# A change to a kernel

A Trainium2 kernel in Tile. Each change is traced through the code before it is run; then its result is given, and at the end why.

## The inputs

The reference program's inputs, by name, type and shape:

~~~text
L0_attn_a_x: float32 [2, 1024, 512]
L0_attn_a_w_in: float32 [2560, 512]
L0_attn_a_w_out: float32 [512, 512]
L0_attn_b_Wq1: float32 [512, 512]
L0_attn_b_Wq2: float32 [512, 512]
L0_attn_b_Wk: float32 [512, 512]
L0_attn_b_Wv: float32 [512, 512]
L0_attn_b_Wlam: float32 [512, 16]
L0_attn_b_Wo: float32 [512, 512]
L0_ffn_w_gate_up: float32 [4096, 512]
L0_ffn_w_proj: float32 [512, 2048]
~~~

## The kernel

This version passes the check below.

~~~python
import math
from contextlib import ExitStack
import concourse.bass as bass
import concourse.tile as tile
from concourse import mybir
from concourse.bass import ts
from concourse.masks import make_identity
from concourse._compat import with_exitstack
F32 = mybir.dt.float32
F32R = mybir.dt.float32r
BF = mybir.dt.bfloat16
AF = mybir.ActivationFunctionType
ALU = mybir.AluOpType
AX = mybir.AxisListType
P = 128
D = 512
NKC = D // P
NT = 2048
NTT = NT // P
SEQ = 1024
BLK = 512
TPB = BLK // P
NBLK = NT // BLK
HD = 32
CHUNK = 64
CPB = BLK // CHUNK
FF = 2048
NF = FF // P
LN_EPS = 1e-5
RMS_EPS = 1.1920928955078125e-07
A_MIN, A_MAX = 0.6, 0.9995
PREFIX_MIN = 1e-6
TERNARY_CUT = 0.501953125
SCALE_MIN = 1e-8
MASKED = -1e30
@with_exitstack
def kernel_body(
    ctx: ExitStack,
    tc: tile.TileContext,
    x: bass.AP,
    w_in_t: bass.AP,
    w_out_t: bass.AP,
    wq1: bass.AP,
    wq2: bass.AP,
    wk: bass.AP,
    wv: bass.AP,
    wlam: bass.AP,
    wo: bass.AP,
    w_gu: bass.AP,
    w_pt: bass.AP,
    out: bass.AP,
):
    nc = tc.nc
    const = ctx.enter_context(tc.tile_pool(name="const", bufs=1))
    xpool = ctx.enter_context(tc.tile_pool(name="xres", bufs=1))
    ps_pools = []
    def open_psum(s, name):
        ps_pools.append((
            s.enter_context(tc.tile_pool(name=f"ps_big_{name}", bufs=2, space=bass.MemoryType.PSUM)),
            s.enter_context(tc.tile_pool(name=f"ps_bank_{name}", bufs=4, space=bass.MemoryType.PSUM)),
        ))
    def big(name):
        return ps_pools[-1][0].tile([P, 2, BLK], F32, tag="big", name=name)
    def bank(name):
        return ps_pools[-1][1].tile([P, BLK], F32, tag="bank", name=name)
    xres = [xpool.tile([P, D], F32, tag=f"x{i}", name=f"x{i}") for i in range(NTT)]
    def load_x(lo, hi):
        for i in range(lo, hi):
            nc.sync.dma_start(out=xres[i], in_=x[ts(i, P), :])
    load_x(0, TPB)
    ident = const.tile([P, P], F32, name="ident")
    make_identity(nc, ident)
    ident16 = const.tile([P, P], BF, name="ident16")
    make_identity(nc, ident16)
    groupmean = const.tile([P, P], BF, name="groupmean")
    nc.vector.memset(groupmean, 0.0)
    for i in range(2):
        nc.vector.memset(groupmean[ts(i, 64), ts(i, 64)], 1.0 / 64)
    ffmean = const.tile([P, 1], F32, name="ffmean")
    nc.vector.memset(ffmean, 1.0 / FF)
    two = const.tile([P, 1], F32, name="two")
    nc.vector.memset(two, 2.0)
    ln_eps = const.tile([P, 1], F32, name="ln_eps")
    nc.vector.memset(ln_eps, LN_EPS)
    rms_eps = const.tile([P, 1], F32, name="rms_eps")
    nc.vector.memset(rms_eps, RMS_EPS)
    def layernorm_stats(pool, tiles, name):
        n = len(tiles)
        mv = pool.tile([P, n, 2], F32, tag="ln_mv", name=f"mv_{name}")
        for j, i in enumerate(tiles):
            st = pool.tile([P, 6], F32, tag="ln_st", name=f"st_{name}_{j}")
            nc.vector.bn_stats(st, xres[i])
            nc.vector.bn_aggr(mv[:, j, :], st)
        rstd = pool.tile([P, n], F32, tag="ln_rstd", name=f"rstd_{name}")
        nc.scalar.activation(rstd, mv[:, :, 1], AF.Sqrt, bias=ln_eps)
        nc.vector.reciprocal(rstd, rstd)
        return mv, rstd
    def normal_transposed(pool, i, j, mv, rstd, name, psum=bank):
        xn = pool.tile([P, D], F32, tag="xn", name=f"xn_{name}")
        nc.vector.tensor_scalar(
            xn, xres[i], mv[:, j, 0:1], rstd[:, j : j + 1], ALU.subtract, ALU.mult
        )
        pt = psum(f"xnt_{name}")
        for c in range(NKC):
            nc.tensor.transpose(pt[:, ts(c, P)], xn[:, ts(c, P)], ident)
        return pt.rearrange("p (c t) -> p c t", c=NKC)
    kept = ctx.enter_context(tc.tile_pool(name="kept", bufs=1, space=bass.MemoryType.DRAM))
    w_kept = [kept.tile([P, 3, D], F32R, tag=f"wk{f}", name=f"w_kept{f}") for f in range(NF)]
    def ternary_chunk(pool, f):
        w32 = pool.tile([P, 3, D], F32, tag="w32", name=f"w32_{f}")
        for e, src in enumerate((
            w_gu[f].rearrange("p c n -> p (c n)"),
            w_gu[NF + f].rearrange("p c n -> p (c n)"),
            w_pt[ts(f, P), :],
        )):
            nc.sync.dma_start(out=w32[:, e, :], in_=src)
        mag = pool.tile([P, 3, D], BF, tag="mag", name=f"mag{f}")
        nc.scalar.activation(mag, w32, AF.Abs)
        sign = pool.tile([P, 3, D], BF, tag="sign", name=f"sign{f}")
        nc.scalar.sign(sign, w32)
        scale = pool.tile([P, 3, D], BF, tag="scale", name=f"scale{f}")
        for e in range(3):
            pm = bank(f"pm{f}_{e}")
            nc.tensor.matmul(pm, groupmean, mag[:, e, :], start=True, stop=True)
            nc.scalar.copy(scale[:, e, :], pm)
        nc.vector.tensor_scalar(scale, scale, SCALE_MIN, None, ALU.max)
        one = pool.tile([P, 3, D], BF, tag="one", name=f"one{f}", bufs=1)
        nc.vector.scalar_tensor_tensor(one, scale, TERNARY_CUT, mag, ALU.mult, ALU.is_lt)
        nc.vector.tensor_sub(scale, scale, mag)
        nc.vector.tensor_add(scale, scale, mag)
        nc.vector.tensor_mul(scale, scale, one)
        nc.vector.tensor_mul(scale, scale, sign)
        w = pool.tile([P, 3, D], F32R, tag="w", name=f"w_made{f}", bufs=1)
        nc.scalar.copy(w, scale)
        nc.sync.dma_start(out=w_kept[f].bitcast(F32), in_=w.bitcast(F32))
    with ExitStack() as s:
        open_psum(s, "a")
        wa = s.enter_context(tc.tile_pool(name="wa", bufs=1))
        ap_ = s.enter_context(tc.tile_pool(name="a_act", bufs=2))
        tp = s.enter_context(tc.tile_pool(name="ternary", bufs=2))
        w_sec = []
        for i in range(5):
            w = wa.tile([P, NKC, D], F32, tag=f"w_in{i}", name=f"w_in{i}")
            nc.sync.dma_start(
                out=w, in_=w_in_t[:, ts(i, D)].rearrange("(c p) n -> p c n", p=P)
            )
            w_sec.append(w)
        w_q, w_k, w_v, w_a, w_g = w_sec
        load_x(TPB, 2 * TPB)
        w_out = wa.tile([P, NKC, D], F32, name="w_out")
        nc.sync.dma_start(out=w_out, in_=w_out_t.rearrange("(c p) n -> p c n", p=P))
        load_x(2 * TPB, NTT)
        headmean = wa.tile([P, NKC, 16], F32, name="headmean")
        nc.gpsimd.memset(headmean, 1.0 / HD)
        for base, sign in ((0, 1), (HD - 1, -1)):
            nc.gpsimd.affine_select(
                out=headmean, in_=headmean, compare_op=ALU.is_ge, fill=0.0, base=base,
                pattern=[[sign * P, NKC], [-sign * HD, 16]], channel_multiplier=sign,
            )
        headrow = wa.tile([16, NKC, P], F32, name="headrow")
        nc.gpsimd.memset(headrow, 1.0)
        for base, sign in ((0, 1), (HD - 1, -1)):
            nc.gpsimd.affine_select(
                out=headrow, in_=headrow, compare_op=ALU.is_ge, fill=0.0, base=base,
                pattern=[[sign * P, NKC], [sign, P]], channel_multiplier=-sign * HD,
            )
        goes_on = wa.tile([P, BLK], F32, name="goes_on")
        nc.gpsimd.memset(goes_on, 1.0)
        nc.gpsimd.memset(goes_on[:, 0:BLK:CHUNK], 0.0)
        a_start = []
        for i in range(2):
            z = wa.tile([P, BLK], F32, name=f"a_start{i}")
            nc.gpsimd.memset(z, 0.0)
            a_start.append(z)
        def a_input(t):
            tiles = range(t * TPB, (t + 1) * TPB)
            mv, rstd = layernorm_stats(ap_, tiles, f"a{t}")
            xt = ap_.tile([P, NKC, BLK], F32, tag="xt", name=f"a_xt{t}")
            for j, i in enumerate(tiles):
                pt = normal_transposed(ap_, i, j, mv, rstd, f"a{i}")
                nc.scalar.copy(xt[:, :, ts(j, P)], pt)
            return xt
        def project(po, w, c, xt):
            for k in range(NKC):
                nc.tensor.matmul(
                    po, w[:, k, ts(c, P)], xt[:, k, :], start=(k == 0), stop=(k == NKC - 1)
                )
        quantised = [range(0, 1), range(1, 6), range(6, 11), range(11, NF)]
        before = [None] * NKC
        xt = a_input(0)
        for t in range(NBLK):
            q = ap_.tile([P, NKC, BLK], F32, tag="q", name=f"q{t}", bufs=1)
            pss = bank(f"pss{t}")
            for c in range(NKC):
                pq = bank(f"pq{t}_{c}")
                project(pq, w_q, c, xt)
                nc.scalar.copy(q[:, c, :], pq)
                sq = ap_.tile([P, BLK], F32, tag="sq", name=f"sq{t}_{c}")
                nc.scalar.square(sq, pq)
                nc.tensor.matmul(
                    pss[:16, :], headmean[:, c, :], sq, start=(c == 0), stop=(c == NKC - 1)
                )
            rq = ap_.tile([16, BLK], F32, tag="rq", name=f"rq{t}")
            nc.scalar.activation(rq, pss[:16, :], AF.Sqrt, bias=rms_eps[:16])
            nc.vector.reciprocal(rq, rq)
            for f in quantised[t]:
                ternary_chunk(tp, f)
            yt = ap_.tile([P, NKC, BLK], F32, tag="yt", name=f"yt{t}", bufs=1)
            for c in range(NKC):
                n = f"{t}_{c}"
                kv, ag = big(f"kv{n}"), big(f"ag{n}")
                project(kv[:, 0, :], w_k, c, xt)
                project(kv[:, 1, :], w_v, c, xt)
                project(ag[:, 0, :], w_a, c, xt)
                project(ag[:, 1, :], w_g, c, xt)
                u = ap_.tile([P, BLK], F32, tag="u", name=f"u{n}")
                nc.scalar.activation(u, kv[:, 0, :], AF.Tanh)
                v = ap_.tile([P, BLK], F32, tag="v", name=f"v{n}")
                nc.scalar.copy(v, kv[:, 1, :])
                a = ap_.tile([P, BLK], F32, tag="a", name=f"a{n}")
                nc.scalar.activation(a, ag[:, 0, :], AF.Sigmoid, bias=two)
                gate = ap_.tile([P, BLK], F32, tag="gate", name=f"gate{n}")
                nc.scalar.activation(gate, ag[:, 1, :], AF.Sigmoid)
                nc.gpsimd.tensor_mul(u, u, v)
                nc.vector.tensor_scalar(a, a, A_MIN, A_MAX, ALU.max, ALU.min)
                start = a_start[c % 2]
                nc.vector.tensor_copy(start[:, 0:BLK:CHUNK], a[:, 0:BLK:CHUNK])
                nc.vector.memset(a[:, 0:BLK:CHUNK], 0.0)
                prefix = ap_.tile([P, BLK], F32, tag="prefix", name=f"prefix{n}")
                nc.vector.tensor_tensor_scan(prefix, a, start, 0.0, ALU.mult, ALU.add)
                inv = ap_.tile([P, BLK], F32, tag="inv", name=f"inv{n}")
                nc.vector.tensor_scalar(inv, prefix, PREFIX_MIN, None, ALU.max)
                nc.vector.reciprocal(inv, inv)
                nc.gpsimd.tensor_mul(u, u, inv)
                acc = ap_.tile([P, BLK], F32, tag="acc", name=f"acc{n}")
                nc.vector.tensor_tensor_scan(acc, goes_on, u, 0.0, ALU.mult, ALU.add)
                state = ap_.tile([P, CPB + 1], F32, tag=f"state{c}", name=f"state{n}")
                if t % (SEQ // BLK) == 0:
                    nc.vector.memset(state[:, 0:1], 0.0)
                else:
                    nc.vector.tensor_copy(state[:, 0:1], before[c][:, CPB : CPB + 1])
                nc.vector.tensor_tensor_scan(
                    state[:, 1 : CPB + 1],
                    acc[:, CHUNK - 1 : BLK : CHUNK],
                    prefix[:, CHUNK - 1 : BLK : CHUNK],
                    state[:, 0:1],
                    ALU.add,
                    ALU.mult,
                )
                before[c] = state
                nc.vector.tensor_tensor(
                    acc.rearrange("p (n i) -> p n i", i=CHUNK),
                    acc.rearrange("p (n i) -> p n i", i=CHUNK),
                    state[:, 0:CPB].unsqueeze(2).to_broadcast([P, CPB, CHUNK]),
                    ALU.add,
                )
                nc.gpsimd.tensor_mul(acc, acc, prefix)
                pr = bank(f"pr{n}")
                nc.tensor.matmul(pr, headrow[:, c, :], rq, start=True, stop=True)
                qn = ap_.tile([P, BLK], F32, tag="qn", name=f"qn{n}")
                nc.vector.tensor_mul(qn, pr, q[:, c, :])
                nc.vector.tensor_mul(acc, acc, qn)
                nc.gpsimd.tensor_sub(acc, acc, v)
                nc.vector.tensor_mul(acc, acc, gate)
                nc.gpsimd.tensor_add(yt[:, c, :], acc, v)
            if t + 1 < NBLK:
                xt = a_input(t + 1)
            for j in range(TPB):
                po = bank(f"a_out{t}_{j}")
                for k in range(NKC):
                    nc.tensor.matmul(
                        po, yt[:, k, ts(j, P)], w_out[:, k, :],
                        start=(k == 0), stop=(k == NKC - 1),
                    )
                xi = xres[t * TPB + j]
                nc.vector.tensor_add(xi, xi, po)
    rings = []
    def ring(name):
        return rings[-1].tile([P, BLK], F32, tag="ring", name=name)
    def feed_forward(which, store):
        with ExitStack() as s:
            wqp = s.enter_context(tc.tile_pool(name=f"wq{which}", bufs=1))
            ws = [wqp.tile([P, 3, D], F32R, tag=f"w{f}", name=f"w{which}_{f}") for f in range(NF)]
            fp = s.enter_context(tc.tile_pool(name=f"ff{which}", bufs=2))
            rings.append(
                s.enter_context(
                    tc.tile_pool(name=f"ff_ring{which}", bufs=4, space=bass.MemoryType.PSUM)
                )
            )
            ps_out = s.enter_context(
                tc.tile_pool(name=f"ff_out{which}", bufs=1, space=bass.MemoryType.PSUM)
            )
            def ff_input(t):
                tiles = range(t * TPB, (t + 1) * TPB)
                mv, rstd = layernorm_stats(fp, tiles, f"f{which}_{t}")
                xs = fp.tile([P, 2, NKC, BLK], F32R, tag="xs", name=f"xs{which}_{t}")
                for j, i in enumerate(tiles):
                    n = f"f{which}_{i}"
                    pt = normal_transposed(fp, i, j, mv, rstd, n, ring)
                    hi, lo = (xs[:, e, :, ts(j, P)] for e in range(2))
                    nc.scalar.copy(hi, pt)
                    nc.vector.tensor_sub(lo, pt, hi.bitcast(F32))
                return xs
            def gate_up(t, f, xs, ssq):
                n = f"{which}_{t}_{f}"
                pg, pu = ring(f"g{n}"), ring(f"u{n}")
                for part, po in enumerate((pg, pu)):
                    for k in range(NKC):
                        for e in range(2):
                            nc.tensor.matmul(
                                po, ws[f][:, part, ts(k, P)], xs[:, e, k, :],
                                start=(k == 0 and e == 0), stop=(k == NKC - 1 and e == 1),
                            )
                h = fp.tile([P, BLK], F32, tag="h", name=f"h{n}")
                nc.scalar.activation(h, pg, AF.Silu)
                nc.vector.tensor_mul(h, h, pu)
                hp = fp.tile([P, 2, BLK], F32R, tag="hs", name=f"hs{n}", bufs=3)
                nc.scalar.copy(hp[:, 0, :], h)
                nc.vector.tensor_sub(hp[:, 1, :], h, hp[:, 0, :].bitcast(F32))
                if f == 0:
                    nc.scalar.square(ssq, h)
                else:
                    sq = fp.tile([P, BLK], F32, tag="sq", name=f"sq{n}")
                    nc.scalar.square(sq, h)
                    nc.gpsimd.tensor_add(ssq, ssq, sq)
                return hp
            def down(f, hp, po):
                for j in range(TPB):
                    for e in range(2):
                        nc.tensor.matmul(
                            po[j], hp[:, e, ts(j, P)], ws[f][:, 2, :],
                            start=(f == 0 and e == 0), stop=(f == NF - 1 and e == 1),
                        )
            def finish_block(t, ssq, po):
                pm = ring(f"msq{which}_{t}")
                for j in range(TPB):
                    nc.tensor.matmul(
                        pm[:, j : j + 1], ssq[:, ts(j, P)], ffmean, start=True, stop=True
                    )
                inv = fp.tile([P, TPB], F32, tag="inv", name=f"inv{which}_{t}")
                nc.scalar.activation(inv, pm[:, :TPB], AF.Sqrt, bias=rms_eps)
                nc.vector.reciprocal(inv, inv)
                for j in range(TPB):
                    i = t * TPB + j
                    nc.vector.scalar_tensor_tensor(
                        xres[i], po[j], inv[:, j : j + 1], xres[i], ALU.mult, ALU.add
                    )
                    if store:
                        nc.sync.dma_start(out=out[ts(i, P), :], in_=xres[i])
            for f in range(NF):
                nc.sync.dma_start(out=ws[f].bitcast(F32), in_=w_kept[f].bitcast(F32))
            xs = ff_input(0)
            waiting = []
            def down_one():
                t, f, hp, po, ssq = waiting.pop(0)
                down(f, hp, po)
                if f == NF - 1:
                    finish_block(t, ssq, po)
            for t in range(NBLK):
                ssq = fp.tile([P, BLK], F32, tag="ssq", name=f"ssq{which}_{t}")
                po = [
                    ps_out.tile([P, BLK], F32, tag=f"out{j}", name=f"f_out{which}_{t}_{j}")
                    for j in range(TPB)
                ]
                for f in range(NF):
                    hp = gate_up(t, f, xs, ssq)
                    if waiting:
                        down_one()
                    waiting.append((t, f, hp, po, ssq))
                    if f == NF // 2 and t + 1 < NBLK:
                        xs_next = ff_input(t + 1)
                xs = xs_next
            while waiting:
                down_one()
            rings.pop()
    feed_forward(0, False)
    NQ = SEQ // P
    NG = 4
    NH = 16
    QB = BLK // P
    HV = HD + 1
    with ExitStack() as s:
        b1 = s.enter_context(tc.tile_pool(name="b_one", bufs=1))
        b2 = s.enter_context(tc.tile_pool(name="b_two", bufs=2))
        ps_ring = s.enter_context(
            tc.tile_pool(name="b_ring", bufs=7, space=bass.MemoryType.PSUM)
        )
        ps_y = s.enter_context(tc.tile_pool(name="b_y", bufs=1, space=bass.MemoryType.PSUM))
        kd = s.enter_context(tc.tile_pool(name="b_dram", bufs=2, space=bass.MemoryType.DRAM))
        def ring_bank(name, dtype=F32):
            return ps_ring.tile(
                [P, BLK if dtype == F32 else 2 * BLK], dtype, tag="ring", name=name
            )
        causal = b1.tile([P, P], F32, name="causal")
        nc.gpsimd.memset(causal, 0.0)
        nc.gpsimd.affine_select(
            out=causal, in_=causal, compare_op=ALU.is_ge, fill=MASKED, base=0,
            pattern=[[-1, P]], channel_multiplier=1,
        )
        ones = b1.tile([P, P], BF, name="ones")
        nc.gpsimd.memset(ones, 1.0)
        head_of = b1.tile([32 + NH, NKC, P], F32, name="head_of")
        nc.gpsimd.memset(head_of, 0.0)
        for base in (0, 32):
            nc.gpsimd.affine_select(
                out=head_of, in_=head_of, compare_op=ALU.not_equal, fill=1.0, base=base,
                pattern=[[8, 2], [1, 2], [2, 4], [0, HD]], channel_multiplier=-1,
            )
        rows_of = [slice(0, NH), slice(32, 32 + NH)]
        maxima = []
        for i in range(4):
            m = b1.tile([P, QB, P], BF, name=f"maxima{i}")
            nc.gpsimd.memset(m, 0.0)
            maxima.append(m)
        w_l = b1.tile([P, NKC, NH], F32, name="w_l")
        nc.sync.dma_start(out=w_l, in_=wlam.rearrange("(c p) n -> p c n", p=P))
        val = b1.tile([P, NQ, NH + 1, HV], F32, name="val")
        nc.gpsimd.memset(val[:, :, :, HD:HV], 1.0)
        nc.gpsimd.memset(val[:, :, NH, 0:HD], 0.0)
        pairs = [
            (b, g, p, par)
            for b in range(NT // SEQ) for g in range(NG) for p in range(2) for par in range(2)
        ]
        stats, xts, scratch, stacks, nmax, lams, totals, shares = {}, {}, {}, {}, {}, {}, {}, {}
        def load_weights(b, g):
            w = b2.tile([P, NKC, D], F32, tag="w", name=f"w_qk{b}_{g}")
            src = wq1 if g < 2 else wq2
            nc.sync.dma_start(
                out=w[:, :, 0:256],
                in_=src[:, ts(g % 2, 256)].rearrange("(c p) n -> p c n", p=P),
            )
            nc.sync.dma_start(
                out=w[:, :, 256:384], in_=wk[:, ts(g, P)].rearrange("(c p) n -> p c n", p=P)
            )
            return w
        def normal_stats(b):
            stats[b] = layernorm_stats(b2, range(b * NQ, (b + 1) * NQ), f"b{b}")
            xts[b] = b1.tile([P, NKC, SEQ], F32, tag="xt", name=f"b_xt{b}")
        def normalise(b, j):
            i = b * NQ + j
            pt = normal_transposed(b2, i, j, *stats[b], f"b{i}", ring_bank)
            nc.scalar.copy(xts[b][:, :, ts(j, P)], pt)
        def values(b, w_v):
            xt = xts[b]
            for j in range(NQ):
                pv = ring_bank(f"pv{b}_{j}")
                for k in range(NKC):
                    nc.tensor.matmul(
                        pv, xt[:, k, ts(j, P)], w_v[:, k, :], start=(k == 0), stop=(k == NKC - 1)
                    )
                nc.vector.tensor_copy(
                    val[:, j, 0:NH, 0:HD], pv.rearrange("p (h d) -> p h d", d=HD)
                )
        def load_values(b):
            w_v = b2.tile([P, NKC, D], F32, tag="w", name=f"w_v{b}")
            nc.sync.dma_start(out=w_v, in_=wv.rearrange("(c p) n -> p c n", p=P))
            return w_v
        def lambdas(b):
            lam = b1.tile([32 + NH, SEQ], F32, tag="lam", name=f"lam{b}")
            for e in range(2):
                po = ring_bank(f"pl{b}_{e}")
                for k in range(NKC):
                    nc.tensor.matmul(
                        po[rows_of[1]], w_l[:, k, :], xts[b][:, k, ts(e, BLK)],
                        start=(k == 0), stop=(k == NKC - 1),
                    )
                nc.scalar.activation(lam[rows_of[1], ts(e, BLK)], po[rows_of[1]], AF.Sigmoid)
            lams[b] = lam
        def project(b, g, kind, e, w):
            n = f"{b}_{g}_{kind}"
            po = ring_bank(f"pq{n}_{e}")
            for k in range(NKC):
                nc.tensor.matmul(
                    po, w[:, k, ts(kind, P)], xts[b][:, k, ts(e, BLK)],
                    start=(k == 0), stop=(k == NKC - 1),
                )
            parts = b2.tile([P, 2, BLK], F32R, tag="parts", name=f"parts{n}_{e}")
            hi, lo = parts[:, 0, :], parts[:, 1, :]
            if kind == 2:
                nc.scalar.copy(hi, po)
                nc.vector.tensor_sub(lo, po, hi.bitcast(F32))
            else:
                scale = 1.0 / math.sqrt(HD)
                nc.scalar.mul(hi, po, scale)
                nc.vector.scalar_tensor_tensor(
                    lo, po, scale, hi.bitcast(F32), ALU.mult, ALU.subtract
                )
            if e == 0:
                scratch[b, g, kind] = kd.tile([4, 2, HD, SEQ], F32, tag=f"sc{kind}", name=f"sc{n}")
            sc = scratch[b, g, kind]
            for r in range(2):
                for i in range(4):
                    nc.sync.dma_start(
                        out=sc[i, r, :, ts(e, BLK)], in_=parts[ts(i, HD), r, :].bitcast(F32)
                    )
        def load_stack(b, g, kind, i):
            n = f"{b}_{g}_{kind}_{i}"
            sc = scratch[b, g, kind]
            if kind == 2:
                st = b2.tile([P, SEQ], F32R, tag="ks", name=f"ks{n}", bufs=4)
                for r in range(4):
                    nc.sync.dma_start(out=st[ts(r, HD)].bitcast(F32), in_=sc[i, r // 2])
            else:
                st = b2.tile([P, SEQ], F32R, tag="qs", name=f"qs{n}", bufs=6)
                for r in range(2):
                    nc.sync.dma_start(
                        out=st[ts(r, 2 * HD)].bitcast(F32),
                        in_=sc[i].rearrange("e d n -> (e d) n"),
                    )
            stacks[b, g, kind, i] = st
        def load_stacks(pair):
            b, g, p, par = pair
            for e in range(2):
                if par == 0:
                    load_stack(b, g, 2, 2 * p + e)
                load_stack(b, g, par, 2 * p + e)
        def operands(pair, e):
            b, g, p, par = pair
            i = 2 * p + e
            return stacks[b, g, 2, i], stacks[b, g, par, i], 4 * g + i
        def name(pair):
            return "_".join(map(str, pair))
        max_banks = [
            [(0, 0, 128, (0, 1)), (1, 0, 256, (0, 1)), (2, 0, 384, (0,)), (2, 0, 384, (1,))],
            [(j, 0, 512, (e,)) for j in (3, 4) for e in range(2)],
            [(4, 512, 128, (0, 1)), (5, 0, 512, (0,)), (5, 0, 512, (1,))],
            [(5, 512, 256, (0, 1)), (6, 0, 512, (0,)), (6, 0, 512, (1,))],
            [(6, 512, 384, (0,)), (6, 512, 384, (1,)), (7, 0, 512, (0,))],
            [(7, 0, 512, (1,)), (7, 512, 512, (0,)), (7, 512, 512, (1,))],
        ]
        def maxima_step(pair, step):
            if step == 0:
                nmax[pair] = b2.tile([P, 2, NQ, 2], F32, tag="nmax", name=f"nmax{name(pair)}")
            for i, (j, first, nk, heads) in enumerate(max_banks[step]):
                po = ring_bank(f"s{name(pair)}_{step}_{i}")[:, : len(heads) * nk]
                po = po.rearrange("p (e n) -> p e n", n=nk)
                for x, e in enumerate(heads):
                    ks, qs, _ = operands(pair, e)
                    nc.tensor.matmul(
                        po[:, x, :], qs[:, ts(j, P)], ks[:, first : first + nk],
                        start=True, stop=True,
                    )
                if first + nk == (j + 1) * P:
                    diagonal = po[:, :, nk - P :]
                    nc.vector.tensor_tensor(
                        diagonal, diagonal,
                        causal.unsqueeze(1).to_broadcast([P, len(heads), P]), ALU.add,
                    )
                nc.vector.tensor_reduce(
                    nmax[pair][:, first // BLK, j, heads[0] : heads[-1] + 1], po,
                    AX.X, ALU.max, negate=True,
                )
        turned = {}
        n_maxima = [0]
        def split_maxima(pair, half):
            m = maxima[n_maxima[0] % 4]
            n_maxima[0] += 1
            src = nmax[pair][:, 0, ts(half, QB), :]
            if half:
                nc.vector.tensor_tensor(src, src, nmax[pair][:, 1, ts(half, QB), :], ALU.min)
            part = m.rearrange("p j (d e r) -> p j d e r", d=2, e=2)
            rest = b2.tile([P, QB, 2], F32, tag="mrest", name=f"mrest{name(pair)}_{half}")
            nc.gpsimd.tensor_copy(part[:, :, 0, :, 0], src)
            nc.gpsimd.tensor_sub(rest, src, part[:, :, 0, :, 0])
            nc.gpsimd.tensor_copy(part[:, :, 0, :, 1], rest)
            nc.gpsimd.tensor_sub(part[:, :, 0, :, 2], rest, part[:, :, 0, :, 1])
            nc.gpsimd.tensor_copy(part[:, :, 1, :, 0:3], part[:, :, 0, :, 0:3])
            turned[pair, half] = m
        def turn_maxima(pair, half):
            m = turned[pair, half]
            po = ring_bank(f"mt{name(pair)}_{half}", BF)[:, 0:BLK]
            for j in range(QB):
                nc.tensor.transpose(po[:, ts(j, P)], m[:, j, :], ident16)
            mt = b2.tile([P, BLK], BF, tag="mt", name=f"mt_s{name(pair)}_{half}", bufs=4)
            nc.vector.tensor_copy(mt, po)
            turned[pair, half] = mt
        units = [(qb, kb) for qb in range(2) for kb in range((qb + 1) * QB)]
        outs = {}
        def weights_step(pair, step):
            made, banks = [], {}
            for u in (2 * step, 2 * step + 1):
                qb, kb = units[u]
                lo = max(0, kb - qb * QB) * P
                made.append((u, kb, lo, BLK - lo, kb >= qb * QB))
            for u, kb, lo, nq, _ in made:
                for e in range(2):
                    ks, qs, _ = operands(pair, e)
                    banks[u, e] = ring_bank(f"t{name(pair)}_{u}_{e}")
                    q0 = (qb + 1) * BLK - nq
                    nc.tensor.matmul(
                        banks[u, e][:, :nq], ks[:, ts(kb, P)], qs[:, q0 : q0 + nq],
                        start=True, stop=False,
                    )
            for i, (u, kb, lo, nq, _) in enumerate(made):
                for e in range(2):
                    rows = slice(64 * i + 32 * e, 64 * i + 32 * e + 3)
                    nc.tensor.matmul(
                        banks[u, e][:, :nq], ones[rows], turned[pair, qb][rows, lo:],
                        start=False, stop=True,
                    )
            steps = []
            for u, kb, lo, nq, diagonal in made:
                pr = b2.tile([P, 2, BLK], F32, tag="pr", name=f"pr{name(pair)}_{u}", bufs=4)
                for e in range(2):
                    nc.scalar.activation(pr[:, e, :nq], banks[u, e][:, :nq], AF.Exp)
                if diagonal:
                    nc.gpsimd.affine_select(
                        out=pr[:, :, :P], in_=pr[:, :, :P], compare_op=ALU.is_ge, fill=0.0,
                        base=0, pattern=[[0, 2], [1, P]], channel_multiplier=-1,
                    )
                steps.append((pair, u, pr))
            return steps
        def weigh(pair, u, pr):
            b, g, p, par = pair
            qb, kb = units[u]
            lo = max(0, kb - qb * QB) * P
            if kb == 0:
                outs[pair] = ps_y.tile([P, BLK], F32, tag="y", name=f"y{name(pair)}_{qb}")
            y = outs[pair]
            last = kb == (qb + 1) * QB - 1
            for e in range(2):
                h = operands(pair, e)[2]
                nc.tensor.matmul(
                    y[64 * e : 64 * e + 64, lo:],
                    val[:, kb].rearrange("p h d -> p (h d)")[:, HV * h : HV * h + 64],
                    pr[:, e, : BLK - lo],
                    start=(kb == 0), stop=last,
                )
            if not last:
                return
            ys = b2.tile([P, BLK], F32, tag="ys", name=f"ys{name(pair)}_{qb}")
            c = g % 2
            if par == 0 and p == 0 and g % 2 == 0 and qb == 0:
                if g == 0:
                    totals[b] = b1.tile([32 + NH, SEQ], F32, tag="tot", name=f"tot{b}")
                    nc.gpsimd.memset(totals[b], 1.0)
                shares[b, g // 2] = b1.tile(
                    [P, NKC, SEQ], F32, tag=f"share{g // 2}", name=f"share{b}_{g // 2}"
                )
            nc.scalar.copy(ys, y)
            for e in range(2):
                i = 2 * p + e
                nc.sync.dma_start(
                    out=shares[b, g // 2][ts(i, HD), 2 * c + par, ts(qb, BLK)],
                    in_=ys[64 * e : 64 * e + HD],
                )
                h = 8 * c + 2 * i + par
                nc.sync.dma_start(
                    out=totals[b][32 * (g // 2) + h : 32 * (g // 2) + h + 1, ts(qb, BLK)],
                    in_=ys[64 * e + HD : 64 * e + HV],
                )
        def divide(b):
            for e in range(2):
                part = totals[b][:, ts(e, BLK)]
                nc.vector.reciprocal(part, part)
            part = totals[b][rows_of[1]]
            nc.vector.tensor_mul(part, part, lams[b][rows_of[1]])
        def combine(b, c, e):
            y1, y2 = (shares[b, half][:, c, ts(e, BLK)] for half in range(2))
            for half, y in enumerate((y1, y2)):
                r = ring_bank(f"r{b}_{c}_{e}_{half}")
                nc.tensor.matmul(
                    r, head_of[rows_of[half], c, :], totals[b][rows_of[half], ts(e, BLK)],
                    start=True, stop=True,
                )
                nc.vector.tensor_mul(y, y, r)
            nc.gpsimd.tensor_sub(y1, y1, y2)
        def load_out(b):
            w_o = b2.tile([P, NKC, D], F32, tag="w", name=f"w_o{b}")
            nc.sync.dma_start(out=w_o, in_=wo.rearrange("(c p) n -> p c n", p=P))
            return w_o
        def project_out(b, j, w_o):
            po = ring_bank(f"b_out{b}_{j}")
            for k in range(NKC):
                nc.tensor.matmul(
                    po, shares[b, 0][:, k, ts(j, P)], w_o[:, k, :],
                    start=(k == 0), stop=(k == NKC - 1),
                )
            xi = xres[b * NQ + j]
            nc.vector.tensor_add(xi, xi, po)
        STEPS = len(max_banks)
        beside = {}
        def at(n, step, f, *args):
            beside.setdefault((n, step), []).append((f, args))
        held = {}
        def hold(key, f, *args):
            held[key] = f(*args)
        for n, pair in enumerate(pairs):
            b, g, p, par = pair
            following = pairs[n + 1] if n + 1 < len(pairs) else None
            if following:
                at(n, 2, split_maxima, following, 0)
                at(n, 3, turn_maxima, following, 0)
                at(n + 1, 0, split_maxima, following, 1)
                at(n + 1, 1, turn_maxima, following, 1)
            if n + 2 < len(pairs):
                at(n, 1, load_stacks, pairs[n + 2])
            nb, ng = divmod(4 * b + g + 1, NG)
            if p == 0 and nb < NT // SEQ:
                def part(kind, e, nb=nb, ng=ng):
                    return lambda: project(nb, ng, kind, e, held["w", nb, ng])
                if par == 0:
                    at(n, 0, lambda nb=nb, ng=ng: hold(("w", nb, ng), load_weights, nb, ng))
                    for t, kind, e in ((1, 2, 0), (2, 2, 1), (4, 0, 0), (5, 0, 1)):
                        at(n, t, part(kind, e))
                else:
                    for t, e in ((2, 0), (4, 1)):
                        at(n, t, part(1, e))
            if g == 2 and p == 1 and b + 1 < NT // SEQ:
                if par == 0:
                    at(n, 0, normal_stats, b + 1)
                for t in range(4):
                    at(n, 1 + t, normalise, b + 1, 4 * par + t)
            if g == 3 and p == 1 and b + 1 < NT // SEQ:
                if par == 0:
                    at(n, 0, lambda b=b: hold(("v", b + 1), load_values, b + 1))
                else:
                    at(n + 1, 0, lambda b=b: values(b + 1, held["v", b + 1]))
                    at(n + 1, 0, lambda b=b: hold(("o", b), load_out, b))
                    at(n + 1, 1, lambda b=b: divide(b))
                    at(n + 1, 1, lambda b=b: lambdas(b + 1))
                    for e in range(2):
                        for c in range(NKC):
                            at(n + 1, 2 + 2 * e + c // 2, combine, b, c, e)
                    for j in range(NQ):
                        m, t = (n + 1, 5) if j < 2 else (n + 2, (j - 2) // 3)
                        at(m, t, lambda b=b, j=j: project_out(b, j, held["o", b]))
        normal_stats(0)
        w0, wv0 = load_weights(0, 0), load_values(0)
        for j in range(NQ):
            normalise(0, j)
        for kind in (2, 0, 1):
            for e in range(2):
                project(0, 0, kind, e, w0)
        load_stacks(pairs[0])
        load_stacks(pairs[1])
        values(0, wv0)
        lambdas(0)
        for step in range(STEPS):
            maxima_step(pairs[0], step)
            if step == 1:
                split_maxima(pairs[0], 0)
        split_maxima(pairs[0], 1)
        turn_maxima(pairs[0], 0)
        turn_maxima(pairs[0], 1)
        ordered = ExitStack()
        ordered.enter_context(tc.manual_schedule(engines={mybir.EngineType.PE}))
        waiting = []
        for n, pair in enumerate(pairs):
            for step in range(STEPS):
                made = weights_step(pair, step)
                for w in waiting:
                    weigh(*w)
                waiting = made
                for f, args in beside.get((n, step), ()):
                    f(*args)
                if n + 1 < len(pairs):
                    maxima_step(pairs[n + 1], step)
        for w in waiting:
            weigh(*w)
        ordered.close()
        w_o = load_out(1)
        divide(1)
        for e in range(2):
            for c in range(NKC):
                combine(1, c, e)
            for j in range(e * QB, (e + 1) * QB):
                project_out(1, j, w_o)
    feed_forward(1, True)
_INS = [
    "x", "w_in_t", "w_out_t", "wq1", "wq2", "wk", "wv", "wlam", "wo", "w_gu", "w_pt",
]
def kernel(
    L0_attn_a_x,
    L0_attn_a_w_in,
    L0_attn_a_w_out,
    L0_attn_b_Wq1,
    L0_attn_b_Wq2,
    L0_attn_b_Wk,
    L0_attn_b_Wv,
    L0_attn_b_Wlam,
    L0_attn_b_Wo,
    L0_ffn_w_gate_up,
    L0_ffn_w_proj,
):
    import numpy as _np
    import concourse.bacc as _bacc
    from concourse.bass_utils import run_bass_kernel_spmd as _run
    shape = _np.shape(L0_attn_a_x)
    gate_up = _np.asarray(L0_ffn_w_gate_up).reshape(2 * NF, P, NKC, P).transpose(0, 3, 2, 1)
    def by_parity(w):
        w = _np.asarray(w).reshape(D, 2, 4, 2, HD)
        return w.transpose(0, 1, 3, 2, 4).reshape(D, D)
    given = [
        _np.asarray(L0_attn_a_x).reshape(NT, D),
        _np.asarray(L0_attn_a_w_in).T,
        _np.asarray(L0_attn_a_w_out).T,
        by_parity(L0_attn_b_Wq1),
        by_parity(L0_attn_b_Wq2),
        L0_attn_b_Wk,
        L0_attn_b_Wv,
        L0_attn_b_Wlam,
        by_parity(_np.asarray(L0_attn_b_Wo).T).T,
        gate_up,
        _np.asarray(L0_ffn_w_proj).T,
    ]
    nc = _bacc.Bacc("TRN2", target_bir_lowering=False, num_devices=1)
    arrays, args = {}, []
    for name, a in zip(_INS, given):
        a = _np.ascontiguousarray(a)
        arrays[f"in_{name}_dram"] = a
        args.append(
            nc.dram_tensor(
                f"in_{name}_dram", a.shape, mybir.dt.from_np(a.dtype), kind="ExternalInput"
            ).ap()
        )
    args.append(nc.dram_tensor("out_dram", (NT, D), F32, kind="ExternalOutput").ap())
    with tile.TileContext(nc) as tc:
        kernel_body(tc, *args)
    r = _run(nc, [arrays], core_ids=[0])
    return _np.asarray(r.results[0]["out_dram"]).reshape(shape)
~~~

## The check

Each version is built for the chip and then run in the instruction-level simulator with its race detector on. The run must end, and the outputs must be finite and agree with the reference within bounds. A version can fail by a data race, a semaphore race, a deadlock, NaN or inf, wrong values, a read of memory that it has not written, or a refusal by the build. The simulator fills memory that was never written with NaN and refuses most reads of bytes that still belong to an earlier tile. Tile gives a tile its slot at its first write; tiles of one tag take their slots in the order in which the code first writes them, while other ready work may be reordered; a deadlock over slots is found when the kernel is built.

## Change 1, to the kernel above

~~~diff
--- before.py
+++ after.py
@@ -106,33 +106,36 @@
         return pt.rearrange("p (c t) -> p c t", c=NKC)
     kept = ctx.enter_context(tc.tile_pool(name="kept", bufs=1, space=bass.MemoryType.DRAM))
     w_kept = [kept.tile([P, 3, D], F32R, tag=f"wk{f}", name=f"w_kept{f}") for f in range(NF)]
-    def ternary_chunk(pool, f):
-        w32 = pool.tile([P, 3, D], F32, tag="w32", name=f"w32_{f}")
-        for e, src in enumerate((
-            w_gu[f].rearrange("p c n -> p (c n)"),
-            w_gu[NF + f].rearrange("p c n -> p (c n)"),
-            w_pt[ts(f, P), :],
-        )):
-            nc.sync.dma_start(out=w32[:, e, :], in_=src)
-        mag = pool.tile([P, 3, D], BF, tag="mag", name=f"mag{f}")
-        nc.scalar.activation(mag, w32, AF.Abs)
-        sign = pool.tile([P, 3, D], BF, tag="sign", name=f"sign{f}")
-        nc.scalar.sign(sign, w32)
-        scale = pool.tile([P, 3, D], BF, tag="scale", name=f"scale{f}")
-        for e in range(3):
-            pm = bank(f"pm{f}_{e}")
-            nc.tensor.matmul(pm, groupmean, mag[:, e, :], start=True, stop=True)
-            nc.scalar.copy(scale[:, e, :], pm)
-        nc.vector.tensor_scalar(scale, scale, SCALE_MIN, None, ALU.max)
-        one = pool.tile([P, 3, D], BF, tag="one", name=f"one{f}", bufs=1)
-        nc.vector.scalar_tensor_tensor(one, scale, TERNARY_CUT, mag, ALU.mult, ALU.is_lt)
-        nc.vector.tensor_sub(scale, scale, mag)
-        nc.vector.tensor_add(scale, scale, mag)
-        nc.vector.tensor_mul(scale, scale, one)
-        nc.vector.tensor_mul(scale, scale, sign)
-        w = pool.tile([P, 3, D], F32R, tag="w", name=f"w_made{f}", bufs=1)
-        nc.scalar.copy(w, scale)
-        nc.sync.dma_start(out=w_kept[f].bitcast(F32), in_=w.bitcast(F32))
+    W_EARLY = 10
+    class Ternary:
+        def __init__(self, pool, f, tiles):
+            self.pool, self.f, self.n = pool, f, f"{f}_{tiles[0]}"
+            self.shape = [P, len(tiles), D]
+            self.w = pool.tile(self.shape, F32R, tag="w32", name=f"w32_{self.n}")
+            w32 = self.w.bitcast(F32)
+            for i, e in enumerate(tiles):
+                src = w_pt[ts(f, P), :] if e == 2 else w_gu[e * NF + f].rearrange("p c n -> p (c n)")
+                nc.sync.dma_start(out=w32[:, i, :], in_=src)
+            self.mag = pool.tile(self.shape, BF, tag="mag", name=f"mag{self.n}")
+            nc.scalar.activation(self.mag, w32, AF.Abs)
+            self.sign = pool.tile(self.shape, BF, tag="sign", name=f"sign{self.n}")
+            nc.scalar.sign(self.sign, w32)
+            self.scale = None
+        def mean(self, i, psum):
+            if self.scale is None:
+                self.scale = self.pool.tile(self.shape, BF, tag="scale", name=f"scale{self.n}")
+            pm = psum(f"pm{self.n}_{i}")
+            nc.tensor.matmul(pm, groupmean, self.mag[:, i, :], start=True, stop=True)
+            nc.scalar.copy(self.scale[:, i, :], pm)
+        def finish(self, dst):
+            scale, mag = self.scale, self.mag
+            nc.vector.tensor_scalar(scale, scale, SCALE_MIN, None, ALU.max)
+            one = self.pool.tile(self.shape, BF, tag="one", name=f"one{self.n}", bufs=1)
+            nc.vector.scalar_tensor_tensor(one, scale, TERNARY_CUT, mag, ALU.mult, ALU.is_lt)
+            nc.vector.tensor_sub(scale, scale, mag)
+            nc.vector.tensor_add(scale, scale, mag)
+            nc.vector.tensor_mul(scale, scale, one)
+            nc.vector.tensor_mul(dst, scale, self.sign)
     with ExitStack() as s:
         open_psum(s, "a")
         wa = s.enter_context(tc.tile_pool(name="wa", bufs=1))
@@ -172,47 +175,91 @@
             z = wa.tile([P, BLK], F32, name=f"a_start{i}")
             nc.gpsimd.memset(z, 0.0)
             a_start.append(z)
-        def a_input(t):
-            tiles = range(t * TPB, (t + 1) * TPB)
-            mv, rstd = layernorm_stats(ap_, tiles, f"a{t}")
-            xt = ap_.tile([P, NKC, BLK], F32, tag="xt", name=f"a_xt{t}")
-            for j, i in enumerate(tiles):
-                pt = normal_transposed(ap_, i, j, mv, rstd, f"a{i}")
-                nc.scalar.copy(xt[:, :, ts(j, P)], pt)
-            return xt
+        class Input:
+            def __init__(self, t):
+                self.t = t
+                self.tiles = range(t * TPB, (t + 1) * TPB)
+                self.mv, self.rstd = layernorm_stats(ap_, self.tiles, f"a{t}")
+                self.xt = ap_.tile([P, NKC, BLK], F32, tag="xt", name=f"a_xt{t}")
+                self.xn = {}
+            def normal(self, j):
+                i = self.tiles[j]
+                xn = ap_.tile([P, D], F32, tag="xn", name=f"xn_a{i}")
+                nc.vector.tensor_scalar(
+                    xn, xres[i], self.mv[:, j, 0:1], self.rstd[:, j : j + 1],
+                    ALU.subtract, ALU.mult,
+                )
+                self.xn[j] = xn
+            def turn(self, j):
+                pt = bank(f"xnt_a{self.tiles[j]}")
+                for c in range(NKC):
+                    nc.tensor.transpose(pt[:, ts(c, P)], self.xn[j][:, ts(c, P)], ident)
+                nc.scalar.copy(self.xt[:, :, ts(j, P)], pt.rearrange("p (c t) -> p c t", c=NKC))
         def project(po, w, c, xt):
             for k in range(NKC):
                 nc.tensor.matmul(
                     po, w[:, k, ts(c, P)], xt[:, k, :], start=(k == 0), stop=(k == NKC - 1)
                 )
-        quantised = [range(0, 1), range(1, 6), range(6, 11), range(11, NF)]
-        before = [None] * NKC
-        xt = a_input(0)
-        for t in range(NBLK):
-            q = ap_.tile([P, NKC, BLK], F32, tag="q", name=f"q{t}", bufs=1)
+        def queries(t, xt):
+            q = ap_.tile([P, NKC, BLK], F32, tag="q", name=f"q{t}")
             pss = bank(f"pss{t}")
+            late = []
+            def mean_square(c, sq):
+                nc.tensor.matmul(
+                    pss[:16, :], headmean[:, c, :], sq, start=(c == 0), stop=(c == NKC - 1)
+                )
             for c in range(NKC):
                 pq = bank(f"pq{t}_{c}")
                 project(pq, w_q, c, xt)
                 nc.scalar.copy(q[:, c, :], pq)
                 sq = ap_.tile([P, BLK], F32, tag="sq", name=f"sq{t}_{c}")
                 nc.scalar.square(sq, pq)
-                nc.tensor.matmul(
-                    pss[:16, :], headmean[:, c, :], sq, start=(c == 0), stop=(c == NKC - 1)
-                )
+                if late:
+                    mean_square(*late.pop())
+                late.append((c, sq))
+                if t and c < 3:
+                    quantise(c)
+            mean_square(*late.pop())
             rq = ap_.tile([16, BLK], F32, tag="rq", name=f"rq{t}")
             nc.scalar.activation(rq, pss[:16, :], AF.Sqrt, bias=rms_eps[:16])
             nc.vector.reciprocal(rq, rq)
-            for f in quantised[t]:
-                ternary_chunk(tp, f)
+            if t:
+                quantise(3)
+            return q, rq
+        chunk = [Ternary(tp, 0, range(3))]
+        def quantise(i):
+            now = chunk[0]
+            if now is None:
+                return
+            if i < 3:
+                now.mean(i, bank)
+                return
+            now.finish(now.w)
+            nc.sync.dma_start(out=w_kept[now.f].bitcast(F32), in_=now.w.bitcast(F32))
+            chunk[0] = Ternary(tp, now.f + 1, range(3)) if now.f + 1 < W_EARLY else None
+        s.enter_context(tc.manual_schedule(engines={mybir.EngineType.PE}))
+        before = [None] * NKC
+        first = Input(0)
+        for j in range(TPB):
+            first.normal(j)
+            first.turn(j)
+        xt = first.xt
+        q, rq = queries(0, xt)
+        for t in range(NBLK):
             yt = ap_.tile([P, NKC, BLK], F32, tag="yt", name=f"yt{t}", bufs=1)
+            following = None
             for c in range(NKC):
                 n = f"{t}_{c}"
                 kv, ag = big(f"kv{n}"), big(f"ag{n}")
                 project(kv[:, 0, :], w_k, c, xt)
                 project(kv[:, 1, :], w_v, c, xt)
+                if c:
+                    quantise(c - 1)
                 project(ag[:, 0, :], w_a, c, xt)
                 project(ag[:, 1, :], w_g, c, xt)
+                if following and c > 1:
+                    for j in (2 * c - 4, 2 * c - 3):
+                        following.turn(j)
                 u = ap_.tile([P, BLK], F32, tag="u", name=f"u{n}")
                 nc.scalar.activation(u, kv[:, 0, :], AF.Tanh)
                 v = ap_.tile([P, BLK], F32, tag="v", name=f"v{n}")
@@ -263,8 +310,18 @@
                 nc.gpsimd.tensor_sub(acc, acc, v)
                 nc.vector.tensor_mul(acc, acc, gate)
                 nc.gpsimd.tensor_add(yt[:, c, :], acc, v)
-            if t + 1 < NBLK:
-                xt = a_input(t + 1)
+                if t + 1 < NBLK and c < 2:
+                    if c == 0:
+                        following = Input(t + 1)
+                    following.normal(0 if c == 0 else 1)
+                if c == NKC - 1:
+                    quantise(3)
+                if following and c == 2:
+                    following.normal(2)
+                    following.normal(3)
+            if following:
+                xt = following.xt
+                q_next, rq_next = queries(t + 1, xt)
             for j in range(TPB):
                 po = bank(f"a_out{t}_{j}")
                 for k in range(NKC):
@@ -274,6 +331,10 @@
                     )
                 xi = xres[t * TPB + j]
                 nc.vector.tensor_add(xi, xi, po)
+                if following:
+                    quantise(j)
+            if following:
+                q, rq = q_next, rq_next
     rings = []
     def ring(name):
         return rings[-1].tile([P, BLK], F32, tag="ring", name=name)
@@ -347,7 +408,7 @@
                     )
                     if store:
                         nc.sync.dma_start(out=out[ts(i, P), :], in_=xres[i])
-            for f in range(NF):
+            for f in range(NF if which else W_EARLY):
                 nc.sync.dma_start(out=ws[f].bitcast(F32), in_=w_kept[f].bitcast(F32))
             xs = ff_input(0)
             waiting = []
@@ -363,6 +424,15 @@
                     for j in range(TPB)
                 ]
                 for f in range(NF):
+                    late = W_EARLY + f // 2
+                    if which == 0 and t == 0 and f % 2 == 0 and late < NF:
+                        for e in range(3):
+                            part = Ternary(fp, late, range(e, e + 1))
+                            part.mean(0, ring)
+                            part.finish(ws[late][:, e : e + 1, :])
+                        nc.sync.dma_start(
+                            out=w_kept[late].bitcast(F32), in_=ws[late].bitcast(F32)
+                        )
                     hp = gate_up(t, f, xs, ssq)
                     if waiting:
                         down_one()
~~~

### Trace

1. The hunks in order.
 - (a) `ternary_chunk` becomes class `Ternary`. The tags `w32`, `mag`, `sign`, `scale`, `one` stay, tag `w` disappears, and the result goes back into `self.w` (F32R) or a given `dst`. `W_EARLY = 10`.
 - (b) `a_input` becomes class `Input` with `normal`/`turn`. `queries` takes over the q part, `q` gets two slots, `mean_square` lags one `c`, and `quantise` spreads the chunks. PE is put under `manual_schedule`.
 - (c) The body interleaves `quantise`, `turn` and `normal`, and `queries(t + 1)` goes before `a_out`.
 - (d) `feed_forward(0)` loads only 10 kept chunks and makes chunks 10..15 itself in `ws[late]`, through `fp` and `ring`.

2. Does phase a still fit? Bytes per partition, each tile rounded to 32 bytes.
 - const: 512+256+256+4*32 = 1152. xres: 32768.
 - wa: 40960+8192+256+2048+2048+4096 = 57600.
 - ap_: ln tags 192, xt 16384, q 16384, xn 4096, sq 4096, rq 4096, yt 8192, eight two-slot tags (u, v, a, gate, prefix, inv, acc, qn) 32768, state 512. Sum 86720.
 - ternary: w32 12288, mag, sign and scale 6144 each, one 3072. Sum 33792.
 - Total 212032. The Trainium skill's SBUF page gives 224 KiB less 16 KiB of descriptor scratch, about 208 KiB. The sum fits with about 800 bytes to spare.
 - For comparison, phase b: const+xres 33920; b_one 82464; b_two 94784; 211168 in all. A total in this range already builds, so the rounding used here is plausible. The margin is thin but positive.

3. Does `feed_forward` fit with the new tags? 33920 + ws 98304 + fp 61696 + new tags (w32 4096, mag, sign and scale 2048 each, one 1024 = 11264) = 205184. It closes.

4. Does the chunk counter reach every early chunk?
 - At t=0 the body calls `quantise(0..2)` at c=1..3 and `quantise(3)` at the end of c=3: chunk 0 is finished and chunk 1 loaded.
 - `queries(1)` calls 0,1,2 after c=0..2 and 3 at its end: chunk 1. The `a_out` loop calls `quantise(j)` for j=0..3: chunk 2.
 - Three a trip for t=0,1,2 gives chunks 0..8. At t=3 the body finishes chunk 9, and `10 < W_EARLY` is false, so `chunk[0]` is None; `following` is None and nothing else is called.
 - Ten chunks are stored, exactly those that `range(NF if which else W_EARLY)` reads at which=0.

5. Are the late chunks made before use, and stored before `feed_forward(1)`?
 - `late = W_EARLY + f // 2` at even f: f=0 gives 10, f=2 gives 11, f=10 gives 15, f=12 gives 16, which `late < NF` rejects.
 - `gate_up(0, late)` comes later in every case, the tightest being 15 made at f=10 and read at f=15.
 - All three slices `[:, e : e + 1, :]` are written before the DMA into `w_kept[late]`. The second pass reads 16 chunks, all written; Tile tracks these DRAM tiles. It closes.

6. Are the values the same?
 - Source for e=0 is `w_gu[f]`, for e=1 `w_gu[NF + f]`, for e=2 `w_pt`, as before.
 - The old code multiplied by sign in BF and copied to F32R. Now `tensor_mul(dst, scale, self.sign)` writes F32R directly. Sign is -1, 0 or 1, so the product equals the BF value either way.
 - In place over `w32`: the last reads of it are `Abs` and `sign`, and `finish` reads `sign`, so the write follows them. Vector already writes F32R in `tensor_sub(lo, ...)`, and the output is in SBUF with matching shape `[P, 1, D]` or `[P, 3, D]`. It closes.

7. Can the fixed PE order lock over `xn` (two slots)? Per trip: `normal(0)` after c=0, `normal(1)` after c=1, `turn(0)` and `turn(1)` inside c=2, `normal(2)` and `normal(3)` after c=2, `turn(2)` and `turn(3)` inside c=3. `normal(2)` waits for `turn(0)`, already earlier on PE; `turn(2)` waits for `normal(2)`, which needs no later PE work. At the start, `normal(j)` and `turn(j)` alternate. No cycle.

8. Can `sq` lock? For c=2, `sq2` needs the slot of `sq0`, read by `mean_square(0)`, which PE runs in c=1 after `pq1`. `sq3` needs `mean_square(1)`, run in c=2 before `pq3`. `pq` is released by the copy and this square, so no bank waits on later PE work.

9. Can the four `bank` slots lock around `pss`?
 - For t>=1 the first writes go pq0, pm0, pq1, pss, pm1, pq2, pm2, pq3, and `pss` is held until the Sqrt after `mean_square(3)`.
 - With strict rotation, pq3 would be the fourth tile after pss and would want its slot, while `mean_square(3)` stands behind pq3 on PE: a cycle.
 - Slots, however, are taken from a free pool. pm1 is freed by `nc.scalar.copy(self.scale[:, i, :], pm)` and pq2 by its two reads, so three slots stay in circulation. The suspicion closes on free-pool allocation.
 - `scale` has two slots, and the copy needs chunk f-2 finished, which is long past.

10. The other tags under the PE order.
 - `big`: kv and ag of c need only ACT reads of c-1.
 - `pr` needs rq, made in `queries(t)` before the body, and is freed by `qn`.
 - `yt` has one slot: yt(t+1) needs `a_out(t)`, which PE runs before body t+1.
 - q(t+1) is written while q(t) may still be read; two slots cover that. rq has two slots.
 - xt(t+1) needs xt(t-1), whose last project was in body t-1.
 - `q, rq = q_next, rq_next` is taken only if `following`. No cycle is found.

11. PSUM groups. The pss accumulation runs with pm and pq matmuls between its steps, each in its own bank. The Trainium skill's PSUM page has `first_mm` clear only the bank written, so pss keeps its bits.

12. In `feed_forward(0)`, PE is not under manual order. Each `pm` in `ring` is freed by one ACT copy, its mag needs only a DMA, and `fp` has no clashing tags. `ws[late]` has its own slot, and its readers come after. The names `late` and `part` shadow nothing used later; `quantise` is defined before `queries(1)` calls it.

13. Stack order: `manual_schedule` is entered on `s` after the pools, so it leaves first, and no PE instruction is traced before it is entered. How a second manual section in one kernel is handled is not printed; the existing one in phase b builds.

14. Weighing: no step found a fault. The riskiest new access is pq3 while pss is held, closed by allocation from the free pool; after it comes the space margin of about 800 bytes. The forecast is a pass, with the remaining weight on a build-time deadlock or a space refusal.

Verdict before the run: it passes the check (chance of passing: 84 in 100).

### Result

The version passed the check.

## Why change 1 passed

A near version produced NaN or inf:

~~~text
NonfiniteError: w_kept10_115 has 196608 nan elements, 100%
~~~

From that version to this one:

~~~diff
--- before.py
+++ after.py
@@ -107,5 +107,5 @@
     kept = ctx.enter_context(tc.tile_pool(name="kept", bufs=1, space=bass.MemoryType.DRAM))
     w_kept = [kept.tile([P, 3, D], F32R, tag=f"wk{f}", name=f"w_kept{f}") for f in range(NF)]
-    W_EARLY = 11
+    W_EARLY = 10
     class Ternary:
         def __init__(self, pool, f, tiles):
~~~

The easiest place to break is the hand-over of chunks. `feed_forward(0)` loads `range(NF if which else W_EARLY)` from `w_kept` and makes the rest from `late = W_EARLY + f // 2`. Phase a must therefore finish and store exactly the first `W_EARLY` chunks.

In phase a, a chunk is stored only by `quantise(3)`. For t = 0, 1, 2 that call comes three times: at the end of the body, in `queries(t + 1)` and at `quantise(j)` with j = 3. At t = 3 `following` is None, so only the body's call remains. That makes 3*3 + 1 = 10 stores, chunks 0 to 9, and `W_EARLY = 10` matches them.

With `W_EARLY = 11`, the last `quantise(3)` stores chunk 9 and builds `Ternary(tp, 10, range(3))`, but no later call takes its means or stores it. The late loop starts at 11, so nothing writes `w_kept[10]`, yet the first pass loads it. The message names `w_kept10_115` with 196608 nan elements, 100%, and 128*3*512 = 196608: the whole tile. The deciding rule is the code's call count, together with the stated check that memory never written is NaN.

On a chip. No chip run of this version is shown, and a pass in the simulator leaves that open.

The trace in hindsight. The forecast was right. Step 4 decided it: three chunks a trip, chunk 9 in the last body, ten in all, and step 5 covers 10 to 15. The near version's message confirms that count.

Step 12 is false in "its mag needs only a DMA": `mag` is written by `AF.Abs` on ScalarE after the DMA, into one of two slots, which from the third part on must first be released by the readers of an earlier part. The other totals recount correctly, 212032 and 205184 among them.

The pass settles the doubts over the margin of about 800 bytes, over `pss` and pq3 in step 9, and over the second manual section in step 13, for build and simulator only. Step 9 rested on free-pool allocation, and step 13 on unprinted builder behaviour.

To carry over. When work is spread over call sites of a loop and a constant tells the consumer how many pieces exist, count the finishing calls through the last trip, where the conditional ones vanish, and compare that total with the constant.
